# A change to a kernel

A Trainium2 kernel in raw Bass. Each change is traced through the code before it is run; then its result is given, and at the end why.

## The inputs

From the reference program:

~~~python
kernel_name = 'mk_seq_preln_d2_jaxref_r8_1499e8'
~~~

The reference program's inputs, by name, type and shape:

~~~text
L0_attn_hidden_states: float32 [4, 1024, 128]
L0_attn_wq: float32 [128, 128]
L0_attn_bq: float32 [128]
L0_attn_wk: float32 [128, 128]
L0_attn_bk: float32 [128]
L0_attn_wv: float32 [128, 128]
L0_attn_bv: float32 [128]
L0_attn_wo: float32 [128, 128]
L0_attn_bo: float32 [128]
L0_attn_wfq: float32 [128, 128]
L0_attn_bfq: float32 [128]
L0_attn_wfg: float32 [128, 128]
L0_attn_bfg: float32 [128]
L0_attn_up: float32 [16, 1, 8]
L0_attn_uz: float32 [16, 1, 8]
L0_ffn_gate_w: float32 [64, 128]
L0_ffn_gate_b: float32 [64]
L0_ffn_w1: float32 [64, 88, 128]
L0_ffn_w2: float32 [64, 128, 88]
L0_ffn_w3: float32 [64, 88, 128]
L0_ffn_ws1: float32 [176, 128]
L0_ffn_ws2: float32 [128, 176]
L0_ffn_ws3: float32 [176, 128]
L1_attn_ln1_g: float32 [128]
L1_attn_ln1_b: float32 [128]
L1_attn_wq: float32 [128, 128]
L1_attn_wk: float32 [128, 128]
L1_attn_wv: float32 [128, 128]
L1_attn_wo: float32 [128, 128]
L1_attn_bo: float32 [128]
L1_attn_ln2_g: float32 [128]
L1_attn_ln2_b: float32 [128]
L1_attn_w_ff1: float32 [128, 512]
L1_attn_b_ff1: float32 [512]
L1_attn_w_ff2: float32 [512, 128]
L1_attn_b_ff2: float32 [128]
L1_attn_w_d: float32 [128, 128]
L1_attn_b_d: float32 [128]
L1_ffn_router_w: float32 [8, 128]
L1_ffn_gate_w: float32 [8, 128, 256]
L1_ffn_gate_b: float32 [8, 256]
L1_ffn_up_w: float32 [8, 128, 256]
L1_ffn_up_b: float32 [8, 256]
L1_ffn_down_w: float32 [8, 256, 128]
L1_ffn_down_b: float32 [8, 128]
~~~

## The kernel

This version passes the check below. Parts that the changes do not touch are left out, as marked.

~~~python
from contextlib import ExitStack
import concourse.bass as bass
from concourse import mybir
F32 = mybir.dt.float32
F32R = mybir.dt.float32r
BF16 = mybir.dt.bfloat16
I32 = mybir.dt.int32
U32 = mybir.dt.uint32
ALU = mybir.AluOpType
ACT = mybir.ActivationFunctionType
X_AXIS = mybir.AxisListType.X
P = 128
D = 128
B, S = 4, 1024
NT = B * S // P
TB = S // P
H0, DH0 = 16, 8
GH = 4
# ... lines 19 to 21 left out
START = 1
def stand_alone(eng):
    eng.nop(nofuse=True)
class Steps:
    def __init__(self, eng, sem, base=0, alone=False):
        self.eng, self.sem, self.base, self.alone, self.n = eng, sem, base, alone, 0
    def done(self, ins):
        ins.then_inc(self.sem, 1)
        self.n += 1
    def settle(self):
        self.eng.wait_ge(self.sem, self.base + self.n)
        if self.alone:
            stand_alone(self.eng)
    def do(self, ins):
        self.done(ins)
        self.settle()
def project_batches(nc, t, sem, ps):
    ctx = ExitStack()
    with ctx:
        def sb(name, shape, dt=F32):
            return ctx.enter_context(nc.sbuf_tensor(name, shape, dt))
# ... lines 43 to 48 left out
        stats = sb("stats", [P, TB, 6])
        mv = sb("mv", [P, TB, 2])
        rstd = sb("rstd", [P, TB])
# ... lines 52 to 62 left out
        X, qkv, gco = t["X"], t["qkv"], t["gco"]
        first_rows, more_rows = sem("p1_first_rows"), sem("p1_more_rows")
        loaded, st_own, own, rst, trd, turned, xts, act, pe = (sem("p1_" + n) for n in (
# ... lines 66 to 102 left out
        def _(pool):
            pool.memset(half[:], -0.5).then_inc(halfs, 1)
            pool.wait_ge(halfs, 1)
            with pool.Fori(0, B) as b:
                pool.wait_ge(st_own, (b + 1) * STAT_STEPS)
                pool.tensor_tensor(rstd[:], rstd[:], half[:], ALU.pow).then_inc(rst, 1)
# ... lines 109 to 118 left out
            pool.wait_ge(own, 3 + DVE_STEPS)
            build_rows(pool, t, slice(0, TB), 0, Steps(pool, t["rows_steps"]))
        @block.vector
        def _(dve):
            def statistics(b):
                s = Steps(dve, st_own, b * STAT_STEPS, alone=True)
                for i in range(TB):
                    s.done(dve.bn_stats(stats[:, i, :], X[:, b * TB + i, :]))
                s.settle()
                for i in range(TB):
                    last = dve.bn_aggr(mv[:, i, :], stats[:, i, :])
                s.do(last)
                s.do(dve.tensor_scalar(rstd[:], mv[:, :, 1], EPS, None, ALU.add))
                assert s.n == STAT_STEPS
            def normalise(b):
                dve.wait_ge(rst, b + 1)
                for i in range(TB):
                    last = dve.tensor_scalar(xn[:, i, :], X[:, b * TB + i, :], mv[:, i, 0:1],
                                             rstd[:, i:i + 1], ALU.subtract, ALU.mult)
                last.then_inc(trd, 1)
            def body(b, first, last):
# ... lines 140 to 147 left out
                for i in range(TB):
                    dve.wait_ge(tok, b * TB + i + 1)
                    dve.tensor_tensor(qkv[:, b * TB + i, :], ps[4 + i % 2][:, 0:3 * D], biases[:],
                                      ALU.add).then_inc(evac, 1)
# ... lines 152 to 174 left out
        def _(a):
# ... lines 176 to 179 left out
            def body(b, first, last):
                s = Steps(a, act, b * ACT_STEPS)
                a.wait_ge(pe, b * PE_STEPS + 1)
                for c in range(2):
                    s.done(a.activation(qT[:, c * 512:(c + 1) * 512], ps[2 + c][:], ACT.Identity,
                                        bias=cols[:, 0:1]))
                a.wait_ge(pe, b * PE_STEPS + 3)
                a.wait_ge(own, 3 + b * DVE_STEPS + 3)
                for c in range(2):
                    s.done(a.activation(cT[:, c * 512:(c + 1) * 512], ps[2 + c][:], ACT.Tanh,
                                        bias=cbias[:, 1:2]))
                a.wait_ge(own, 3 + b * DVE_STEPS)
# ... lines 192 to 200 left out
        def _(e):
            e.wait_ge(loaded, N_LOADED)
            def turn(b):
                e.wait_ge(trd, b + 1)
                for i in range(TB):
                    last = e.transpose(t["tp"][:, i * P:(i + 1) * P], xn[:, i, :], t["ident"][:])
                last.then_inc(turned, 1)
# ... lines 208 to 213 left out
            def body(b, first, last_batch):
# ... lines 215 to 220 left out
                e.wait_ge(own, 3 + b * DVE_STEPS + 2)
# ... lines 222 to 240 left out
def build_rows(pool, t, tiles, g, s):
# ... lines 242 to 246 left out
    tmp = scaled[:].rearrange("p t (h d) -> p t h d", h=GH)
# ... lines 248 to 280 left out
def attend(nc, t, sem, ps):
    ctx = ExitStack()
    with ctx:
        def sb(name, shape, dt=F32):
            return ctx.enter_context(nc.sbuf_tensor(name, shape, dt))
# ... lines 286 to 326 left out
        NF, NE = len(FIRST), len(batch_events(False))
# ... lines 328 to 341 left out
        def _(sp):
            rows = t["ybuf"].rearrange("(p n) d -> p (n d)", p=P)
            n = rows.shape[1] // zeros.shape[1]
            for i in range(n):
                sp.dma_start(rows[:, bass.ts(i, zeros.shape[1])], zeros[:]).then_inc(zeroed, 16)
# ... lines 347 to 381 left out
        def _(e):
            def turned(b, kind, u, c):
                return START + (b * NG + u) * 4 + (2 if kind == "K" else 0) + c + 1
            def event(b, ev, n):
# ... lines 386 to 407 left out
                else:
# ... lines 409 to 412 left out
                    src = {"Q": qrow, "K": krow, "M": mrow}[kind]
# ... lines 414 to 505 left out
        def _(dve):
            def event(b, ev, n):
# ... lines 508 to 531 left out
                elif kind == "X":
                    h, i, c = at
                    dve.reduce_max(mx[:, i, h, c:c + 1], bank[:], X_AXIS).then_inc(tp_free, 1)
                else:
                    q = qT[u % NG][:, at * 512:(at + 1) * 512]
                    dve.tensor_tensor(q, f32(q), bank[:], ALU.add).then_inc(tp_free, 1)
# ... lines 538 to 547 left out
CH = 4
NC = NT // CH
E0, K0, CAP, I0 = 64, 6, 64, 88
# ... lines 551 to 553 left out
def chunks(eng, body):
    body(0, 0, True, False)
    with eng.Fori(0, NC // 2 - 1) as c2:
        for i in range(2):
            body(2 * c2 + 1 + i, (1 + i) % 2, False, False)
    body(NC - 1, 1, False, True)
# ... lines 560 to 562 left out
        last = dve.tensor_scalar(out[:, k, :], src[:, tile, :], mv[:, 0, bass.ds(tile, 1)],
                                 mv[:, 1, bass.ds(tile, 1)], ALU.subtract, ALU.mult)
    return last
def finish_stats(dve, s, stats, mv, tmp, n):
    s.done(dve.tensor_tensor(mv[:, 0, :], stats[:, :, 1], stats[:, :, 4], ALU.add))
    s.done(dve.tensor_tensor(tmp[:, 0, :], stats[:, :, 1], stats[:, :, 4], ALU.subtract))
    s.do(dve.tensor_tensor(tmp[:, 1, :], stats[:, :, 2], stats[:, :, 5], ALU.add))
    s.done(dve.tensor_scalar(mv[:, 0, :], mv[:, 0, :], 0.5, None, ALU.mult))
    s.done(dve.tensor_scalar(tmp[:, 1, :], tmp[:, 1, :], 1.0 / D, EPS, ALU.mult, ALU.add))
    s.do(dve.scalar_tensor_tensor(out=tmp[:, 0, :], in0=tmp[:, 0, :], scalar=0.25, in1=tmp[:, 0, :],
                                  op0=ALU.mult, op1=ALU.mult))
    s.do(dve.tensor_tensor(mv[:, 1, :], tmp[:, 0, :], tmp[:, 1, :], ALU.add))
STATS_STEPS = 7
def output_projection(nc, t, sem, ps):
    ctx = ExitStack()
    with ctx:
        def sb(name, shape, dt=F32):
            return ctx.enter_context(nc.sbuf_tensor(name, shape, dt))
# ... lines 581 to 583 left out
        stats, tmp = sb("stats3", [P, NT, 6]), sb("tmp3", [P, 2, NT])
        X, att, mv = t["X"], t["att"], t["mv"]
        loaded, biased, taken, turned, turned_sb, proj, added, own, varr = (sem("p3_" + n) for n in (
# ... lines 587 to 596 left out
        def _(pool):
            pool.wait_ge(loaded, 32)
            with pool.Fori(0, NC) as c:
                pool.tensor_tensor(X[:, bass.ds(c * CH, CH), :], X[:, bass.ds(c * CH, CH), :],
                                   bo[:].unsqueeze(1).broadcast_to([P, CH, D]), ALU.add).then_inc(biased, 1)
            pool.wait_ge(own, STATS_STEPS)
            pool.tensor_tensor(mv[:, 1, :], mv[:, 1, :], t["neg_half"][:, 0:NT], ALU.pow).then_inc(varr, 1)
            pool.wait_ge(varr, 1)
        @block.scalar
        def _(a):
            with a.Fori(0, NC // 2) as c2:
                for i in range(2):
                    c = 2 * c2 + i
                    a.wait_ge(turned, START + c)
                    a.activation(ctile[:, i, :, :], att[:, bass.ds(c * CH, CH), :], ACT.Copy).then_inc(taken, 1)
# ... lines 612 to 614 left out
        def _(e):
            e.wait_ge(loaded, 32)
            with e.Fori(0, NC // 2) as c2:
                for i in range(2):
# ... lines 619 to 624 left out
                    e.wait_ge(added, START + c)
# ... lines 626 to 630 left out
        def _(dve):
            with dve.Fori(0, NC // 2) as c2:
                for i in range(2):
# ... lines 634 to 636 left out
                    xc = X[:, bass.ds(c * CH, CH), :]
                    dve.tensor_tensor(xc, xc, ps[2 + i][:].rearrange("p (k d) -> p k d", k=CH),
                                      ALU.add).then_inc(added, 1)
                    dve.wait_ge(added, START + c + 1)
                    for k in range(CH):
                        dve.bn_stats(stats[:, c * CH + k, :], X[:, c * CH + k, :]).then_inc(t["stat_sem"], 1)
            dve.wait_ge(t["stat_sem"], NT)
            finish_stats(dve, Steps(dve, own), stats, mv, tmp, NT)
def gate_and_shared(nc, t, sem, ps):
    ctx = ExitStack()
    with ctx:
        def sb(name, shape, dt=F32):
            return ctx.enter_context(nc.sbuf_tensor(name, shape, dt))
# ... lines 650 to 663 left out
        X, mv, keys = t["X"], t["mv"], t["keys"]
        (loaded, norm, turned, turned_sb, up, sil, hrd, down, gat, ex, own, kt, stored, ysum) = (
            sem("p4_" + n) for n in ("loaded", "x_normed", "turned", "turned_copied", "up_done", "silu_done",
                                     "hidden_ready", "down_done", "gate_done", "exp_done", "dve_steps",
                                     "keys_turned", "rows_stored", "z_added"))
# ... lines 669 to 673 left out
        def _(sp):
            for counter in (stored, hrd, ysum, kt, t["keys_in"]):
                sp.sem_inc(counter, START)
            for dst, src in ((gw[:], "gate_wT"), (ws1[:], "ws1T"), (ws3[:], "ws3T"), (ws2[:], "ws2T"),
                             (tokv[:], "tokv")):
                sp.dma_start(dst, t[src]).then_inc(loaded, 16)
            sp.dma_start(gb[:], t["gate_b0"].partition_broadcast(P)).then_inc(loaded, 16)
            with sp.Fori(0, NC // 2) as c2:
                for i in range(2):
                    c = 2 * c2 + i
                    sp.wait_ge(own, FIRST + (c + 1) * DVE_STEPS)
                    sp.dma_start(rows[c], xrow[:, i, :, :]).then_inc(stored, 16)
            sp.wait_ge(stored, START + 16 * NC)
        @block.scalar
        def _(a):
            def exponentials(c, i):
                a.wait_ge(own, FIRST + c * DVE_STEPS + 2)
                a.activation(xrow[:, i, :, D:D + E0], sc[:], ACT.Exp).then_inc(ex, 1)
            def body(c, i, first, last):
                a.wait_ge(up, c + 1)
                a.wait_ge(hrd, START + c)
                a.activation(silu[:], t["bank23"][0:I0, :], ACT.Silu).then_inc(sil, 1)
                if not last:
                    exponentials(c + 1, 1 - i)
# ... lines 698 to 700 left out
        def _(e):
            e.wait_ge(loaded, 16 * 6)
            def turn(c, i):
                e.wait_ge(norm, c + 1)
                for k in range(CH):
                    last = e.transpose(ps[0][:, k * P:(k + 1) * P], xrow[:, i, k, 0:D], t["ident"][:])
                last.then_inc(turned, 1)
            def gate(c, i, first=False):
                e.wait_ge(turned_sb, c + 1)
                if not first:
                    e.wait_ge(own, FIRST + (c - 1) * DVE_STEPS + 2)
# ... lines 712 to 716 left out
            def turn_keys(c):
                e.wait_ge(own, FIRST + (c + 1) * DVE_STEPS)
# ... lines 719 to 723 left out
            def down_rows(c, i):
                e.wait_ge(hrd, START + c + 1)
                e.wait_ge(ysum, START + c)
# ... lines 727 to 754 left out
        def _(dve):
# ... lines 756 to 761 left out
            def normalise(c, i):
                normalise_chunk(dve, xrow[:, i, :, 0:D], X, mv, c).then_inc(norm, 1)
# ... lines 764 to 799 left out
            def finish(c):
# ... lines 801 to 804 left out
                xc = X[:, bass.ds(c * CH, CH), :]
                dve.tensor_tensor(xc, xc, ps[6][:].rearrange("p (k d) -> p k d", k=CH),
                                  ALU.add).then_inc(ysum, 1)
            def body(c, i, first, last):
                if not last:
                    if not first:
                        dve.wait_ge(stored, START + 16 * c)
                    normalise(c + 1, 1 - i)
                picks(c, i, first)
                if not last:
                    turned_rows(c + 1, 1 - i)
                hidden(c, i)
                if not last:
                    logits(c + 1, 1 - i)
                if not first:
                    finish(c - 1)
                if last:
                    finish(c)
# ... lines 823 to 826 left out
            dve.wait_ge(t["keys_in"], START + NC)
def pick_slots(nc, t, sem, ps):
    ctx = ExitStack()
    with ctx:
        def sb(name, shape, dt=F32):
            return ctx.enter_context(nc.sbuf_tensor(name, shape, dt))
# ... lines 833 to 835 left out
        first = sb("firstk", [P, CAP])
# ... lines 837 to 840 left out
        own, turned = sem("p5_dve_steps"), sem("p5_turned")
# ... lines 842 to 865 left out
        def _(e):
            e.wait_ge(own, t["pick_steps"] - 5)
            e.transpose(ps[0][0:CAP, 0:E0], found[:], t["ident"][0:E0, 0:E0]).then_inc(turned, 1)
def routed_experts(nc, t, sem, ps):
    ctx = ExitStack()
    with ctx:
        def sb(name, shape, dt=F32):
            return ctx.enter_context(nc.sbuf_tensor(name, shape, dt))
# ... lines 874 to 889 left out
        (ixr, dxr, gth, turned, turned_sb, up, sil, hrd, down, own, sct, freed, yrd) = (
            sem("p6_" + n) for n in (
                "index_ready", "target_ready", "gathered", "turned", "turned_copied", "up_done",
                "silu_done", "hidden_ready", "down_done", "dve_steps", "scattered", "scatter_over",
                "y_ready"))
# ... lines 895 to 906 left out
        def _(sp):
            for counter in (up, down, yrd, hrd, freed):
                sp.sem_inc(counter, START)
            def body(g, i, before, last, pair):
                if before >= 2:
                    sp.wait_ge(up, START + g - 1)
                sp.dma_start(w1[:, i, :], t["w1T"][:, bass.ds(g * EG * I0, EG * I0)]).then_inc(w13[i], 16)
                sp.dma_start(w3[:, i, :], t["w3T"][:, bass.ds(g * EG * I0, EG * I0)]).then_inc(w13[i], 16)
                if before >= 2:
                    sp.wait_ge(down, START + g - 1)
                sp.dma_start(w2[:, i, :], t["w2T"][:, bass.ds(g * EG * D, EG * D)]).then_inc(wd[i], 16)
            groups(sp, body)
        @block.gpsimd
        def _(pool):
            def gather(g, i, before):
                if before:
                    pool.wait_ge(gth, g * 16 * GT)
                if before >= 2:
                    pool.wait_ge(turned, g - 1)
                    pool.wait_ge(own, (g - 1) * DVE_STEPS)
                stand_alone(pool)
                pool.tensor_copy(sidx[i][:], gidx[:, bass.ds(g * GT, GT)]).then_inc(ixr, 1)
# ... lines 929 to 935 left out
            def scatter(g, i, before):
# ... lines 937 to 939 left out
                pool.wait_ge(own, (g + 1) * DVE_STEPS)
                stand_alone(pool)
                pool.tensor_copy(didx[i][:], dst[:, bass.ds(g * GT, GT)]).then_inc(dxr, 1)
# ... lines 943 to 950 left out
            def body(g, i, before, last, pair):
                if not last:
                    gather(g + 1, 1 - i, before + 1)
                if before:
                    scatter(g - 1, 1 - i, before - 1)
                if last:
                    scatter(g, i, before)
# ... lines 958 to 966 left out
        def _(e):
            def turn(g, i):
                e.wait_ge(gth, (g + 1) * 16 * GT)
                for k in range(GT):
                    last = e.transpose(ps[0][:, k * P:(k + 1) * P], xg[i][:, k, 0:D], t["ident"][:])
                last.then_inc(turned, 1)
# ... lines 973 to 981 left out
            def body(g, i, before, last_group, pair):
                e.wait_ge(turned_sb, g + 1)
                e.wait_ge(w13[i], (pair + 1) * 32)
                e.wait_ge(hrd, START + g)
                for w, bank in ((w1, 1), (w3, 2)):
                    for x in range(EG):
                        last = e.matmul(ps[bank][0:I0, x * CAP:(x + 1) * CAP],
                                        w[:, i, x * I0:(x + 1) * I0], xT[:, x * CAP:(x + 1) * CAP],
                                        start=True, stop=True)
                last.then_inc(up, 1)
                if before:
                    down_rows(g - 1, 1 - i, pair if i else pair - 1)
                if last_group:
                    down_rows(g, i, pair)
                else:
                    turn(g + 1, 1 - i)
            turn(0, 0)
            groups(e, body)
        @block.vector
        def _(dve):
            def addresses(g, i, before):
                s = Steps(dve, own, g * DVE_STEPS)
# ... lines 1004 to 1006 left out
                for k in range(GT):
                    v = xg[i][:, k, D:ROW].rearrange("p (a e) -> p a e", a=2)
                    for o in range(2):
                        h = slice(o * CAP, (o + 1) * CAP)
                        s.done(dve.tensor_copy(sr[h, i, k, :], v[h, :, bass.ds(g * EG + 2 * k + o, 1)]
                                               .squeeze(2)))
                s.settle()
                s.do(dve.tensor_tensor(sr[:, i, :, 0], sr[:, i, :, 0], full[:, bass.ds(g * GT, GT)], ALU.mult))
                d = dst[:, bass.ds(g * GT, GT)]
                s.do(dve.scalar_tensor_tensor(out=d, in0=tok[:, bass.ds(g * GT, GT)],
                                              scalar=float(K0), in1=sr[:, i, :, 1], op0=ALU.mult,
                                              op1=ALU.add))
                s.do(dve.scalar_tensor_tensor(out=d, in0=full[:, bass.ds(g * GT, GT)],
                                              scalar=-8.0, in1=d, op0=ALU.mult, op1=ALU.add))
                s.do(dve.tensor_scalar(d, d, 7.0, None, ALU.add))
# ... lines 1022 to 1025 left out
            def results(g, i):
                dve.wait_ge(freed, START + g)
                dve.wait_ge(down, START + g + 1)
                dve.tensor_tensor(yo[i][:], ps[3][:].rearrange("p (k d) -> p k d", k=GT),
                                  sr[:, i, :, 0].unsqueeze(2).broadcast_to([P, GT, D]),
                                  ALU.mult).then_inc(yrd, 1)
            def body(g, i, before, last, pair):
                dve.wait_ge(sil, g + 1)
                dve.tensor_tensor(hid[:, i, :], silu[:], ps[2][0:I0, :], ALU.mult).then_inc(hrd, 1)
                if before:
                    results(g - 1, 1 - i)
                if last:
                    results(g, i)
                else:
                    addresses(g + 1, 1 - i, before + 1)
                    turned_rows(g + 1)
# ... lines 1042 to 1048 left out
def rstd_of(pool, t, own, steps, ready):
    pool.wait_ge(own, steps)
    pool.tensor_tensor(t["mv"][:, 1, :], t["mv"][:, 1, :], t["neg_half"][:, 0:NT], ALU.pow).then_inc(ready, 1)
def expert_weights(nc, t, sb, sem):
    NF = F1 // P
# ... lines 1054 to 1071 left out
        pool.wait_ge(w["split"], 2)
    w["load"], w["do_split"] = load, split
    return w
def combine(nc, t, sem, ps):
    ctx = ExitStack()
    with ctx:
        def sb(name, shape, dt=F32):
# ... lines 1079 to 1085 stand in the diff
        summed, added, stat, own, var1, nrm = (sem("p7_" + n) for n in (
            "summed", "added", "stats", "dve_steps", "rstd_ready", "normed"))
        block = ctx.enter_context(nc.Block())
        y = t["ybuf"].rearrange("(c k p s) d -> c p k (s d)", k=CH, p=P, s=K0)
        @block.sync
        def _(sp):
            sp.sem_inc(summed, START)
            def load(c, i):
                sp.dma_start(yk[:, i, :, :], y[c]).then_inc(ld[i], 16)
            for c in range(YB):
                load(c, c)
            with sp.Fori(1, NC // YB) as c4:
                for i in range(YB):
                    c = YB * c4 + i
                    sp.wait_ge(summed, START + c - YB + 1)
                    load(c, i)
            t["w7"]["load"](sp)
        @block.gpsimd
        def _(pool):
            rstd_of(pool, t, own, STATS_STEPS, var1)
            rstd_of(pool, t, own, 2 * STATS_STEPS, var1)
# ... lines 1107 to 1134 stand in the diff
    ctx = ExitStack()
    with ctx:
        def sb(name, shape, dt=F32):
            return ctx.enter_context(nc.sbuf_tensor(name, shape, dt))
        CB = TB // CH
        assert CB == 2
        W = CH * P
# ... lines 1142 to 1147 left out
        ktok, vtok = sb("ktok", [P, TB, D]), sb("vtok", [P, NT, D])
# ... lines 1149 to 1154 left out
        stats, tmp = sb("stats8", [P, NT, 6]), sb("tmp8", [P, 2, NT])
        XO, mv = t["XO"], t["mv"]
        ld, nrm, biased, stat, rst, own2, q_own, k_own, added = (sem("p8_" + n) for n in (
            "loaded", "normed", "xo_biased", "stats", "rstd_ready", "stat_steps", "q_steps", "k_steps",
            "added"))
# ... lines 1160 to 1167 left out
        def batches(eng, body):
            body(0, True, False)
            with eng.Fori(1, B - 1) as b:
# ... lines 1171 to 1173 left out
        def _(sp):
            for counter in (k_copied, v_copied, q_copied, added):
                sp.sem_inc(counter, START)
            for dst, n in ((wk[:], "l1_wk"), (wqv[:, 0:D], "l1_wq"), (wqv[:, D:2 * D], "l1_wv"),
                           (wo[:], "l1_wo"), (block32[:], "block32")):
                sp.dma_start(dst, t[n]).then_inc(ld, 16)
            sp.dma_start(bo[:], t["l1_bo"].partition_broadcast(P)).then_inc(ld, 16)
            for i, n in enumerate(("ln1_g", "ln1_b")):
                sp.dma_start(lncol[:, i:i + 1], t[n].rearrange("(p a) -> p a", a=1)).then_inc(ld, 16)
        LOADED = 16 * 8
        @block.gpsimd
        def _(pool):
            t["w7"]["do_split"](pool)
            pool.wait_ge(ld, LOADED)
            with pool.Fori(0, B) as b:
                pool.wait_ge(nrm, (b + 1) * CB)
                xc = XO[:, bass.ds(b * TB, TB), :]
                pool.tensor_tensor(xc, xc, bo[:].unsqueeze(1).broadcast_to([P, TB, D]), ALU.add)\
                    .then_inc(biased, 1)
            rstd_of(pool, t, own2, STATS_STEPS, rst)
            pool.wait_ge(rst, 1)
        @block.tensor
        def _(e):
            e.wait_ge(ld, LOADED)
            def turn(c, i):
                e.wait_ge(nrm, c + 1)
                for k in range(CH):
                    last = e.transpose(ps[0][:, k * P:(k + 1) * P], h[:, i, k, :], t["ident"][:])
                last.then_inc(turned, 1)
# ... lines 1203 to 1218 left out
            def turn_k(b):
                e.wait_ge(k_exp, b + 1)
                e.wait_ge(added, START + b * CB)
# ... lines 1222 to 1245 left out
            def body(b, first, last):
                project(b * CB, 0)
                turn(b * CB + 1, 1)
                if not first:
                    turn_q(b * CB - 1)
                    turn_k(b - 1)
                    context(b - 1)
                project(b * CB + 1, 1)
                if not first:
                    apply(b - 1)
                if not last:
                    turn(b * CB + 2, 0)
                turn_q(b * CB)
                if not first:
                    output(b - 1)
# ... lines 1261 to 1268 left out
        def _(a):
            a.wait_ge(ld, LOADED)
# ... lines 1271 to 1274 left out
            def copy_k(c):
                a.wait_ge(kmm, c + 1)
                a.activation(kT[:, bass.ds(c * W, W)], ps[1][:], ACT.Copy).then_inc(k_copied, 1)
# ... lines 1278 to 1285 left out
            def copy_q(c):
                a.wait_ge(q_turned, c + 1)
                a.activation(qT[:, bass.ds(c * W, W)], ps[4][:], ACT.Copy).then_inc(q_copied, 1)
# ... lines 1289 to 1318 left out
            copy_q(NC - 1)
# ... lines 1320 to 1322 left out
        def _(dve):
            dve.wait_ge(ld, LOADED)
            def normalise(c, i):
                normalise_chunk(dve, h[:, i, :, :], XO, mv, c).then_inc(nrm, 1)
            def less_maxima(c):
                s = Steps(dve, q_own, c * Q_STEPS)
                dve.wait_ge(qvm, c + 1)
                v = [ps[2 + j][:].rearrange("p (k w h d) -> p k w h d", k=2, w=2, h=H1) for j in range(2)]
                for j in range(2):
                    last = dve.reduce_max(qm[:, j * 2 * H1:(j + 1) * 2 * H1]
                                          .rearrange("p (k h) -> p k h", k=2), v[j][:, :, 0, :, :], X_AXIS)
                s.do(last)
                for j in range(2):
                    for k in range(2):
                        m = qm[:, (2 * j + k) * H1:(2 * j + k + 1) * H1]
                        last = dve.tensor_tensor(
                            qs[:, 2 * j + k, :].rearrange("p (h d) -> p h d", h=H1), v[j][:, k, 0, :, :],
                            m.unsqueeze(2).broadcast_to([P, H1, DH1]), ALU.subtract)
                s.done(last)
            def softmax_q(c, first=False):
                s = Steps(dve, q_own, c * Q_STEPS + 2)
                dve.wait_ge(q_exp, c + 1)
                q4 = qe[:].rearrange("p k (h d) -> p (k h) d", h=H1)
                s.do(dve.reduce_sum(qd[:], q4, X_AXIS))
# ... lines 1347 to 1349 left out
                s.done(dve.tensor_tensor(qn[:].rearrange("p k (h d) -> p (k h) d", h=H1), q4,
                                         qd[:].unsqueeze(2).broadcast_to([P, CH * H1, DH1]), ALU.mult))
            def maxima_k(b):
                s = Steps(dve, k_own, b * K_STEPS)
                dve.wait_ge(k_copied, START + (b + 1) * CB)
                s.do(dve.reduce_max(km[:, 0:1], kT[:, bass.ds(b * S, S)], X_AXIS))
                s.done(dve.tensor_scalar(km[:, 1:2], km[:, 0:1], -KSCALE, None, ALU.mult))
            def context(b):
                s = Steps(dve, k_own, b * K_STEPS + 2)
# ... lines 1359 to 1362 left out
            def add(b):
                dve.wait_ge(projected, b + 1)
                dve.wait_ge(biased, b + 1)
                for c in range(CB):
                    xc = XO[:, bass.ds(b * TB + c * CH, CH), :]
                    dve.tensor_tensor(xc, xc, ps[6 + c][:].rearrange("p (k d) -> p k d", k=CH),
                                      ALU.add).then_inc(added, 1)
                dve.wait_ge(added, START + (b + 1) * CB)
                for k in range(TB):
                    dve.bn_stats(stats[:, b * TB + k, :], XO[:, b * TB + k, :]).then_inc(stat, 1)
            def body(b, first, last):
# ... lines 1374 to 1376 left out
                if not last:
                    dve.wait_ge(turned, b * CB + 1)
                    normalise(b * CB + 2, 0)
# ... lines 1380 to 1383 left out
                if not last:
                    dve.wait_ge(turned, b * CB + 2)
                    normalise(b * CB + 3, 1)
                softmax_q(b * CB + 1)
                if not first:
                    add(b - 1)
            normalise(0, 0)
            normalise(1, 1)
# ... lines 1392 to 1394 left out
            add(B - 1)
            dve.wait_ge(stat, NT)
            finish_stats(dve, Steps(dve, own2), stats, mv, tmp, NT)
def feed_forward(nc, t, sem, ps):
    ctx = ExitStack()
    with ctx:
        def sb(name, shape, dt=F32):
            return ctx.enter_context(nc.sbuf_tensor(name, shape, dt))
        NF = FF // P
        wf1, wf2, wd = sb("wf1", [P, FF]), sb("wf2", [P, NF, D]), sb("wd", [P, D])
        lncol, bf1 = sb("ln2col", [P, 2]), sb("bf1", [P, NF])
        bf2, bd = sb("bf2", [P, D]), sb("bd", [P, D])
        h, hT = sb("h2", [P, 2, CH, D]), sb("h2T", [P, 2, CH * P])
# ... lines 1408 to 1414 stand in the diff
                "loaded", "normed", "turned", "turned_copied", "ff1_done", "gelu_done", "ff2_done",
                "y_summed", "y_turned", "y_copied", "wd_done", "x_added", "stats", "dve_steps",
                "rstd_ready", "y_biased", "x_biased"))
        block = ctx.enter_context(nc.Block())
        @block.sync
        def _(sp):
            for counter in (ysum, yts, xs, gl, f2, turned, yturned):
                sp.sem_inc(counter, START)
            for dst, n in ((wf1[:], "w_ff1"), (wd[:], "w_d")):
                sp.dma_start(dst, t[n]).then_inc(ld, 16)
            sp.dma_start(wf2[:], t["w_ff2"].rearrange("(f p) d -> p f d", p=P)).then_inc(ld, 16)
            sp.dma_start(bf1[:], t["b_ff1"]).then_inc(ld, 16)
            sp.dma_start(bf2[:], t["b_ff2"].partition_broadcast(P)).then_inc(ld, 16)
            sp.dma_start(bd[:], t["b_d"].partition_broadcast(P)).then_inc(ld, 16)
            for i, n in enumerate(("ln2_g", "ln2_b")):
                sp.dma_start(lncol[:, i:i + 1], t[n].rearrange("(p a) -> p a", a=1)).then_inc(ld, 16)
        LOADED = 16 * 8
# ... lines 1432 to 1448 stand in the diff
            def turn(c, i):
                e.wait_ge(nrm, c + 1)
                for k in range(CH):
                    last = e.transpose(ps[0][:, k * P:(k + 1) * P], h[:, i, k, :], t["ident"][:])
                last.then_inc(turned, 1)
            def back(c, i, between=None):
                e.wait_ge(gl, START + (c + 1) * NF)
                e.wait_ge(ysum, START + c)
# ... lines 1457 to 1463 left out
                e.wait_ge(ysum, START + c + 1)
# ... lines 1465 to 1474 left out
            def body(c, i, first, last):
                e.wait_ge(hts, c + 1)
                for n in range(NF):
                    if not first:
                        e.wait_ge(gl, START + (c - 1) * NF + n + 1)
                    e.matmul(ps[1 + n][:], wf1[:, n * P:(n + 1) * P], hT[:, i, :], start=True,
                             stop=True).then_inc(f1, 1)
                following = lambda: None if last else turn(c + 1, 1 - i)
                if first:
                    following()
                else:
                    back(c - 1, 1 - i, following)
                if last:
                    back(c, i)
            turn(0, 0)
            chunks(e, body)
        @block.scalar
        def _(a):
            a.wait_ge(ld, LOADED)
            def turned_rows(c, i):
                a.wait_ge(turned, START + c + 1)
                a.activation(hT[:, i, :], ps[0][:], ACT.Identity, bias=lncol[:, 1:2],
# ... lines 1497 to 1500 left out
            def body(c, i, first, last):
                if not first:
                    a.wait_ge(f2, START + c - 1)
                for n in range(NF):
                    a.wait_ge(f1, c * NF + n + 1)
                    a.activation(f[:, i, n, :], ps[1 + n][:], ACT.Gelu_apprx_tanh,
                                 bias=bf1[:, n:n + 1]).then_inc(gl, 1)
                if not last:
                    turned_rows(c + 1, 1 - i)
                if not first:
                    turned_sums(c - 1)
                if last:
                    turned_sums(c)
            turned_rows(0, 0)
            chunks(a, body)
        @block.vector
        def _(dve):
            def normalise(c, i):
                dve.wait_ge(turned, START + c - 1)
                normalise_chunk(dve, h[:, i, :, :], XO, mv, c).then_inc(nrm, 1)
            def back(c, i):
                dve.wait_ge(f2, START + c + 1)
                dve.wait_ge(yb_r, c + 1)
                dve.wait_ge(yturned, START + c)
                dve.tensor_tensor(y[:], ps[5][:].rearrange("p (k d) -> p k d", k=CH), yb[:, i, :, :],
                                  ALU.add).then_inc(ysum, 1)
                dve.wait_ge(d1, c + 1)
                dve.wait_ge(xb_r, c + 1)
                xc = X[:, bass.ds(c * CH, CH), :]
                dve.tensor_tensor(xc, xc, ps[7][:].rearrange("p (k d) -> p k d", k=CH),
                                  ALU.add).then_inc(xs, 1)
# ... lines 1532 to 1537 stand in the diff
                if not first:
                    back(c - 1, 1 - i)
                if last:
# ... lines 1541 to 1548 stand in the diff
        def sb(name, shape, dt=F32):
            return ctx.enter_context(nc.sbuf_tensor(name, shape, dt))
        NF = F1 // P
        w = t["w7"]
        wdn = w["down7"]
        gate, upw = ([w[n + "_high"], w[n + "_low"]] for n in ("gate7", "up7"))
        rw = sb("rw", [P, E1])
# ... lines 1556 to 1565 left out
        X, mv = t["X"], t["mv"]
        ld, nrm, turned, xts, xls, own, ex, rt, pt, ptr, db, ini, gu, sl, hd, dn, ac, st = (
# ... lines 1568 to 1573 left out
        UN = E1 * NF
# ... lines 1575 to 1577 left out
        def _(sp):
            for counter in (hd, turned, st, ac, ini, rt):
                sp.sem_inc(counter, START)
            sp.dma_start(rw[:], t["router_wT"]).then_inc(ld, 16)
            for dst, n in ((bg, "gate_b1"), (bu, "up_b1")):
                sp.dma_start(dst[:].rearrange("p e n -> p (e n)"), t[n]).then_inc(ld, 16)
            sp.dma_start(bdn[:], t["down_b1"]).then_inc(ld, 16)
            with sp.Fori(0, NC // 2) as c2:
                for i in range(2):
                    c = 2 * c2 + i
                    sp.wait_ge(ac, START + (c + 1) * ADDS)
                    sp.dma_start(out[c], acc[:, i, :, :]).then_inc(st, 16)
            sp.wait_ge(st, START + 16 * NC)
        LOADED = 16 * 4
        @block.tensor
        def _(e):
            e.wait_ge(ld, LOADED)
            def turn(c, i):
                e.wait_ge(nrm, c + 1)
                e.wait_ge(ini, START + c)
                for k in range(CH):
                    last = e.transpose(ps[0][:, k * P:(k + 1) * P], xf[:, k, :], t["ident"][:])
                last.then_inc(turned, 1)
            def router(c, i):
                e.wait_ge(xts, 2 * c + 1)
                for k in range(CH):
                    last = e.matmul(ps[1][:, k * E1:(k + 1) * E1], xT[:, k * P:(k + 1) * P], rw[:],
                                    start=True, stop=True)
                last.then_inc(rt, 1)
            def turn_weights(c, i):
                e.wait_ge(own, (c + 1) * DVE_STEPS)
                stand_alone(e)
                for k in range(CH):
                    last = e.transpose(ps[6][0:E1, k * P:(k + 1) * P], pw[:, i, k, :], t["ident"][:])
                last.then_inc(pt, 1)
            def bias(c, i):
                e.wait_ge(ptr, c + 1)
                e.wait_ge(xts, 2 * c + 2)
                for k in range(CH):
                    last = e.matmul(ps[0][:, k * D:(k + 1) * D], pT[:, k * P:(k + 1) * P], bdn[:],
                                    start=True, stop=True)
                last.then_inc(db, 1)
            def down(c, x):
                e.wait_ge(hd, START + c * UN + (x + 1) * NF)
# ... lines 1622 to 1627 left out
            def body(c, i, first, last_chunk):
                for x in range(E1):
                    for n in range(NF):
                        u = x * NF + n
                        if u == 0:
                            e.wait_ge(xls, c + 1)
                        e.wait_ge(hd, START + c * UN + max(u - 1, 0))
                        for bank, wt in ((2, gate), (3, upw)):
                            terms = ((0, xh), (0, xl), (1, xh))
                            for j, (part, rows) in enumerate(terms):
# ... lines 1638 to 1643 stand in the diff
                            elif u == 4:
                                router(c + 1, 1 - i)
                            elif u == 14:
                                turn_weights(c + 1, 1 - i)
                            elif u == 15:
                                bias(c + 1, 1 - i)
                    if x:
                        down(c, x - 1)
                    elif not first:
# ... lines 1653 to 1660 stand in the diff
            a.wait_ge(ld, LOADED)
            def turned_rows(c, i):
                a.wait_ge(turned, START + c + 1)
                a.wait_ge(rt, START + c)
                a.activation(xT[:], ps[0][:], ACT.Copy).then_inc(xts, 1)
                a.activation(xh[:, i, :], ps[0][:], ACT.Copy).then_inc(xts, 1)
            def exponentials(c):
                a.wait_ge(own, c * DVE_STEPS + 2)
                a.activation(prob[:], sc[:], ACT.Exp).then_inc(ex, 1)
            def body(c, i, first, last_chunk):
                for u in range(UN):
                    a.wait_ge(gu, c * UN + u + 1)
# ... lines 1673 to 1685 stand in the diff
            dve.wait_ge(ld, LOADED)
            def bc(ap):
                return ap.unsqueeze(2).broadcast_to([P, CH, E1])
            def route(c, i, u, first=False):
                at = {1: 0, 4: 0, 6: 0, 9: 2, 10: 5, 11: 5 + CH, 12: 7 + CH, 13: 8 + 2 * CH}
                s = Steps(dve, own, c * DVE_STEPS + at.get(u, 0), alone=True)
                if u == 1:
                    dve.wait_ge(turned, START + c)
                    normalise_chunk(dve, xf, X, mv, c).then_inc(nrm, 1)
                elif u == 4:
# ... lines 1696 to 1698 left out
                elif u == 6:
                    dve.wait_ge(rt, START + c + 1)
                    lg = ps[1][:, 0:CH * E1].rearrange("p (k e) -> p k e", k=CH)
                    s.do(dve.reduce_max(mx[:], lg, X_AXIS))
                    s.do(dve.tensor_tensor(sc[:], lg, bc(mx[:]), ALU.subtract))
                elif u == 9:
                    dve.wait_ge(ex, c + 1)
                    s.do(dve.reduce_sum(mx[:], prob[:], X_AXIS))
                    s.do(dve.reciprocal(mx[:], mx[:]))
                    s.do(dve.tensor_tensor(prob[:], prob[:], bc(mx[:]), ALU.mult))
                elif u == 10:
# ... lines 1710 to 1712 left out
                elif u == 11:
                    s.do(dve.tensor_tensor(mx[:], top[:, :, 0], top[:, :, 1], ALU.add))
                    s.done(dve.tensor_scalar(mx[:], mx[:], 1e-9, None, ALU.add))
                elif u == 12:
# ... lines 1717 to 1720 left out
                elif u == 13:
# ... lines 1722 to 1725 left out
                elif u == 14:
                    dve.wait_ge(pt, c + 1)
                    dve.tensor_copy(pT[:], ps[6][0:E1, :]).then_inc(ptr, 1)
                elif u == 15:
# ... lines 1730 to 1732 left out
                    dve.tensor_tensor(acc[:, i, :, :], X[:, bass.ds(c * CH, CH), :],
                                      ps[0][:].rearrange("p (k d) -> p k d", k=CH),
                                      ALU.add).then_inc(ini, 1)
            def add_expert(c, i, x):
                dve.wait_ge(dn, c * E1 + x + 1)
                for k in range(CH):
# ... lines 1739 to 1742 left out
                    dve.scalar_tensor_tensor(out=acc[:, i, k, :], in0=ps[7][:, k * D:(k + 1) * D],
                                             scalar=pw[:, i, k, x:x + 1], in1=acc[:, i, k, :],
                                             op0=ALU.mult, op1=ALU.add).then_inc(ac, 1)
            def body(c, i, first, last_chunk):
                for x in range(E1):
                    for n in range(NF):
                        u = x * NF + n
                        dve.wait_ge(sl, c * UN + u + 1)
# ... lines 1751 to 1756 stand in the diff
                        add_expert(c, i, x - 1)
                    elif not first:
# ... lines 1759 to 1765 stand in the diff
    with ExitStack() as ctx:
        def sb(name, shape, dt=F32, c=ctx):
            return c.enter_context(nc.sbuf_tensor(name, shape, dt))
        def sem(name):
            return ctx.enter_context(nc.semaphore(name))
        psum = ctx.enter_context(nc.psum_tensor("psum", [P, 4096], F32))
# ... lines 1772 to 1777 left out
        t["X"] = sb("X", [P, NT, D])
        t["mv"] = sb("mv_all", [P, 2, NT])
        t["neg_half"] = sb("neg_half", [P, NT])
# ... lines 1781 to 1783 left out
        with nc.Block() as block:
# ... lines 1785 to 1789 left out
            def _(pool):
                pool.memset(t["neg_half"][:], -0.5)
        t["ident"] = ident
        with ExitStack() as c:
            t["qkv"] = sb("qkv", [P, NT, 3 * D], F32, c)
            t["att"] = t["qkv"][:, :, 0:D]
            with ExitStack() as c2:
                t["gco"] = sb("gco", [P, NT, 2, H0], F32, c2)
                attention_buffers(t, lambda n, shape, dt=F32: sb(n, shape, dt, c2), sem)
# ... lines 1799 to 1801 left out
        with ExitStack() as c:
            for n, dt in (("slotv", F32), ("tok", F32), ("full", F32), ("gidx", I32)):
                t[n] = sb(n, [P, E0 // 2], dt, c)
            with ExitStack() as c2:
                t["keys"] = sb("keys", [E0, N_TOK], F32, c2)
# ... lines 1807 to 1809 left out
        t["XO"] = sb("XO", [P, NT, D])
# ... lines 1811 to 1815 left out
def constants(np):
# ... lines 1817 to 1821 left out
    return {
# ... lines 1823 to 1826 left out
        "tokv": (N_TOK - P * np.arange(NT)[None] - part[:, None]).astype(np.float32),
    }
def kernel(**inputs):
# ... lines 1830 to 1860 left out
    t["ybuf"] = nc.dram_tensor("pick_rows", (N_TOK * K0, D), F32, kind="Internal").ap()
# ... lines 1862 to 1864 left out
~~~

## The check

Each version is built for the chip and then run in the instruction-level simulator with its race detector on. The run must end, and the outputs must be finite and agree with the reference within bounds. A version can fail by a data race, a semaphore race, a deadlock, NaN or inf, wrong values, a read of memory that it has not written, or a refusal by the build. The simulator fills memory that was never written with NaN and refuses most reads of bytes that still belong to an earlier tile. The race detector takes semaphore waits and drains, with what follows from them, as order. Queue order serves between TensorE's matmuls and transposes, except in the row-tile case below; on another engine it does not order a compute instruction's write after an earlier compute instruction's read, whatever the distance. It also counts as data races, when nothing orders them, two engines on one PSUM bank and 32-partition quadrant, reads included; two matmuls from different row tiles of one tiling mode into one bank and quadrant; and two Pool instructions in which different Q7 cores both read or both write the same 16 partitions, the cores being counted from each operand's start partition. A wait on an engine's compute instruction covers its earlier compute instructions. Most reads of SBUF or PSUM bytes last written under another tensor's name are refused, padding included.

## Change 1, to the kernel above

~~~diff
--- before.py
+++ after.py
@@ -1079,7 +1079,7 @@
             return ctx.enter_context(nc.sbuf_tensor(name, shape, dt))
         YB = 4
         yk = sb("yk", [P, YB, CH, K0 * D])
-        ysum = sb("ysumt", [P, CH, D])
+        ysum = sb("ysumt", [P, 2, CH, D])
         stats, tmp = sb("stats7", [P, NT, 6]), sb("tmp7", [P, 2, NT])
         X, XO, mv = t["X"], t["XO"], t["mv"]
         ld = [sem(f"p7_rows_loaded_{i}") for i in range(YB)]
@@ -1107,28 +1107,40 @@
             pool.wait_ge(var1, 2)
         @block.vector
         def _(dve):
-            with dve.Fori(0, NC // YB) as c4:
+            def statistics(src, c, done):
+                for k in range(CH):
+                    dve.bn_stats(stats[:, c * CH + k, :], src[:, c * CH + k, :]).then_inc(done, 1)
+            def add(c, i, count, first=False):
+                dve.wait_ge(ld[i], count)
+                for k in range(CH):
+                    last = dve.reduce_sum(ysum[:, i % 2, k, :], yk[:, i, k, :].rearrange("p (s d) -> p d s", s=K0),
+                                          X_AXIS)
+                last.then_inc(summed, 1)
+                if not first:
+                    dve.wait_ge(added, c)
+                    statistics(X, c - 1, stat)
+                dve.wait_ge(summed, START + c + 1)
+                xc = X[:, bass.ds(c * CH, CH), :]
+                dve.tensor_tensor(xc, xc, ysum[:, i % 2, :, :], ALU.add).then_inc(added, 1)
+            for c in range(YB):
+                add(c, c, 16, first=c == 0)
+            with dve.Fori(1, NC // YB) as c4:
                 for i in range(YB):
-                    c = YB * c4 + i
-                    dve.wait_ge(ld[i], (c4 + 1) * 16)
-                    for k in range(CH):
-                        last = dve.reduce_sum(ysum[:, k, :], yk[:, i, k, :].rearrange("p (s d) -> p d s", s=K0),
-                                              X_AXIS)
-                    last.then_inc(summed, 1)
-                    dve.wait_ge(summed, START + c + 1)
-                    xc = X[:, bass.ds(c * CH, CH), :]
-                    dve.tensor_tensor(xc, xc, ysum[:], ALU.add).then_inc(added, 1)
-                    dve.wait_ge(added, c + 1)
-                    for k in range(CH):
-                        dve.bn_stats(stats[:, c * CH + k, :], X[:, c * CH + k, :]).then_inc(stat, 1)
+                    add(YB * c4 + i, i, (c4 + 1) * 16)
+            dve.wait_ge(added, NC)
+            statistics(X, NC - 1, stat)
             dve.wait_ge(stat, NT)
             finish_stats(dve, Steps(dve, own), stats, mv, tmp, NT)
             dve.wait_ge(var1, 1)
-            with dve.Fori(0, NC) as c:
+            def normalise(c):
                 normalise_chunk(dve, XO[:, bass.ds(c * CH, CH), :], X, mv, c).then_inc(nrm, 1)
-                dve.wait_ge(nrm, c + 1)
-                for k in range(CH):
-                    dve.bn_stats(stats[:, c * CH + k, :], XO[:, c * CH + k, :]).then_inc(stat, 1)
+            normalise(0)
+            with dve.Fori(1, NC) as c:
+                normalise(c)
+                dve.wait_ge(nrm, c)
+                statistics(XO, c - 1, stat)
+            dve.wait_ge(nrm, NC)
+            statistics(XO, NC - 1, stat)
             dve.wait_ge(stat, 2 * NT)
             finish_stats(dve, Steps(dve, own, STATS_STEPS), stats, mv, tmp, NT)
 def linear_attention(nc, t, sem, ps):
@@ -1408,7 +1420,7 @@
         f = sb("f2", [P, 2, NF, CH * P])
         y, yT = sb("y2", [P, CH, D]), sb("y2T", [P, CH * P])
         yb = sb("yb2", [P, 2, CH, D])
-        stats, tmp = sb("stats9", [P, NT, 6]), sb("tmp9", [P, 2, NT])
+        stats, tmp = sb("stats9", [P, NT, 6]), sb("tmp9", [P, 2, CH])
         X, XO, mv = t["X"], t["XO"], t["mv"]
         ld, nrm, turned, hts, f1, gl, f2, ysum, yturned, yts, d1, xs, stat, own, rst, yb_r, xb_r = (
             sem("p9_" + n) for n in (
@@ -1432,17 +1444,23 @@
         @block.gpsimd
         def _(pool):
             pool.wait_ge(ld, LOADED)
-            with pool.Fori(0, NC // 2) as c2:
-                for i in range(2):
-                    c = 2 * c2 + i
-                    cs = bass.ds(c * CH, CH)
-                    pool.wait_ge(ysum, START + c)
-                    pool.tensor_tensor(yb[:, i, :, :], XO[:, cs, :],
-                                       bf2[:].unsqueeze(1).broadcast_to([P, CH, D]), ALU.add).then_inc(yb_r, 1)
-                    pool.tensor_tensor(X[:, cs, :], X[:, cs, :],
-                                       bd[:].unsqueeze(1).broadcast_to([P, CH, D]), ALU.add).then_inc(xb_r, 1)
-            rstd_of(pool, t, own, STATS_STEPS, rst)
-            pool.wait_ge(rst, 1)
+            def rstd(c):
+                v = mv[:, 1, bass.ds(c * CH, CH)]
+                pool.wait_ge(own, (c + 1) * STATS_STEPS)
+                pool.tensor_tensor(v, v, t["neg_half"][:, 0:CH], ALU.pow).then_inc(rst, 1)
+            def body(c, i, first, last):
+                cs = bass.ds(c * CH, CH)
+                pool.wait_ge(ysum, START + c)
+                pool.tensor_tensor(yb[:, i, :, :], XO[:, cs, :],
+                                   bf2[:].unsqueeze(1).broadcast_to([P, CH, D]), ALU.add).then_inc(yb_r, 1)
+                pool.tensor_tensor(X[:, cs, :], X[:, cs, :],
+                                   bd[:].unsqueeze(1).broadcast_to([P, CH, D]), ALU.add).then_inc(xb_r, 1)
+                if not first:
+                    rstd(c - 1)
+                if last:
+                    rstd(c)
+            chunks(pool, body)
+            pool.wait_ge(rst, NC)
         @block.tensor
         def _(e):
             e.wait_ge(ld, LOADED)
@@ -1532,6 +1550,10 @@
                 dve.wait_ge(xs, START + c + 1)
                 for k in range(CH):
                     dve.bn_stats(stats[:, c * CH + k, :], X[:, c * CH + k, :]).then_inc(stat, 1)
+                dve.wait_ge(stat, (c + 1) * CH)
+                cs = bass.ds(c * CH, CH)
+                finish_stats(dve, Steps(dve, own, c * STATS_STEPS, alone=True), stats[:, cs, :],
+                             mv[:, :, cs], tmp, CH)
             def body(c, i, first, last):
                 if not last:
                     normalise(c + 1, 1 - i)
@@ -1541,8 +1563,6 @@
                     back(c, i)
             normalise_chunk(dve, h[:, 0, :, :], XO, mv, 0).then_inc(nrm, 1)
             chunks(dve, body)
-            dve.wait_ge(stat, NT)
-            finish_stats(dve, Steps(dve, own), stats, mv, tmp, NT)
 def experts_of_two(nc, t, sem, ps):
     ctx = ExitStack()
     with ctx:
@@ -1638,6 +1658,10 @@
                                 m = e.matmul(ps[bank + 2 * (u % 2)][:], wt[part][:, x, n * P:(n + 1) * P],
                                              rows[:, i, :], start=(j == 0), stop=(j == len(terms) - 1))
                         m.then_inc(gu, 1)
+                        if first and u == 2:
+                            turn_weights(c, i)
+                        if first and u == 3:
+                            bias(c, i)
                         if not last_chunk:
                             if u == 2:
                                 turn(c + 1, 1 - i)
@@ -1653,8 +1677,8 @@
                         down(c - 1, E1 - 1)
                 if last_chunk:
                     down(c, E1 - 1)
-            for step in (turn, router, turn_weights, bias):
-                step(0, 0)
+            turn(0, 0)
+            router(0, 0)
             chunks(e, body)
         @block.scalar
         def _(a):
@@ -1673,13 +1697,14 @@
                     a.wait_ge(hd, START + c * UN + max(u - 1, 0))
                     a.activation(sil[:, u % 2, :], ps[2 + 2 * (u % 2)][:], ACT.Silu,
                                  bias=bg[:, u // NF, u % NF:u % NF + 1]).then_inc(sl, 1)
+                    if first and u == 0:
+                        exponentials(c)
                     if not last_chunk:
                         if u == 2:
                             turned_rows(c + 1, 1 - i)
                         elif u == 7:
                             exponentials(c + 1)
             turned_rows(0, 0)
-            exponentials(0)
             chunks(a, body)
         @block.vector
         def _(dve):
@@ -1751,6 +1776,9 @@
                         dve.scalar_tensor_tensor(out=hid[:, x % 2, n, :], in0=ps[3 + 2 * (u % 2)][:],
                                                  scalar=bu[:, x, n:n + 1], in1=sil[:, u % 2, :],
                                                  op0=ALU.add, op1=ALU.mult).then_inc(hd, 1)
+                        if first and u < 4:
+                            for v in ((6,), (9, 10, 11, 12, 13), (14,), (15,))[u]:
+                                route(c, i, v, first=True)
                         if not last_chunk:
                             route(c + 1, 1 - i, u)
                     if x:
@@ -1759,7 +1787,7 @@
                         add_expert(c - 1, 1 - i, E1 - 1)
                 if last_chunk:
                     add_expert(c, i, E1 - 1)
-            for u in range(UN):
+            for u in (1, 4):
                 route(0, 0, u, first=True)
             chunks(dve, body)
 def network(nc, t):
~~~

### Trace

1. The diff, in order.
- combine: `ysumt` goes from [P, CH, D] to [P, 2, CH, D]. The DVE loop is split into `statistics`, `add` and `normalise`, and statistics run one chunk late, on `summed`, `added`, `stat`, `nrm`.
- feed_forward, buffers: `tmp9` shrinks to [P, 2, CH].
- feed_forward, Pool: the loop becomes `chunks`, with `rstd(c)` per chunk on `own`, `rst`, `mv`.
- feed_forward, DVE: `finish_stats` runs per chunk on `stats[:, cs, :]` and `mv[:, :, cs]`, and the final call is removed.
- experts_of_two, TensorE: `turn_weights(0)` and `bias(0)` move from the prologue to u == 2 and u == 3 of the first body (banks 6 and 0, `pt`, `db`).
- experts_of_two, ACT: `exponentials(0)` moves to u == 0.
- experts_of_two, DVE: the prologue keeps u = 1 and 4. Routes 6, 9 to 13, 14 and 15 follow hidden units 0, 1, 2 and 3.

2. combine, reuse of `ysum`. Can `reduce_sum` of chunk c overwrite slot i % 2 while the add of c-2 still reads it? Chunk 2 writes slot 0, last read by the add of chunk 0. `add(1)` ran `dve.wait_ge(added, 1)`, which covers that add. In the middle, chunk 5 reuses slot 1 of chunk 3, and `add(4)` waited for `added` >= 4. The parity of i is the parity of c since YB is 4. Closed by the `added` wait one call earlier.

3. combine, data into and out of the add. `summed` >= START + c + 1 covers the four reductions of chunk c. The Fori begins at c4 = 1, c = 4, count 32, matching the second load of each slot. Chunk 31 does not exist: NT = 32, CH = 4, NC = 8, so the last is c = 7 at c4 = 1. The tail waits `added` >= 8 and takes chunk 7's statistics, giving `stat` = 32 = NT. The loader waits `summed` >= START + c - 3, the reduction that last read that slot.

4. combine, second half. `normalise(0)`, then c = 1..7: normalise c, wait `nrm` >= c, statistics of c-1. At c = 1 the value 1 proves chunk 0 written. After the loop `nrm` >= 8 precedes chunk 7's statistics and also ends all reads of `mv` before the second `finish_stats` writes it. `stat` reaches 64. The old values in `stats` were read under `own` waits before `var1`. Nothing is open here. The extra 2 KiB is small.

5. feed_forward, `mv`. Normalisation reads the XO statistics in `mv`, while `finish_stats` now writes X statistics into it chunk by chunk. Can the write for chunk c hit a read not finished? The write of chunk c comes in `back(c)`, after `dve.wait_ge(f2, START + c + 1)`. That count needs gelu of chunk c, hence `hts`, `turned` and TensorE's `nrm` wait >= c+1, which is the increment of the normalisation that read chunk c. Later normalisations read other columns. Closed by the `nrm` to `f2` chain.

6. feed_forward, steps and scratch. `finish_stats` makes 7 increments, STATS_STEPS, so bases are 0, 7, ..., 49. The seventh is a `do`, so `tmp` is free before the next chunk. `stat` >= (c+1)*4 precedes each. Pool's `rstd(c)` waits `own` >= 7(c+1), reads what step 7 wrote, and `neg_half` is written at the start. Pool's last wait is `rst` >= 8.

7. feed_forward, a cycle between Pool and DVE? Pool body 1 waits `ysum` >= START + 1 from `back(0)`, does its adds, then waits `own` >= 7. `back(0)` needs `yb_r` >= 1 and `xb_r` >= 1, both from Pool body 0. In the last body `rstd(7)` waits 56, and `back(7)` needs `yb_r` = `xb_r` = 8, issued before it. No cycle.

8. experts_of_two, early exchange. DVE's route 6 waits `rt` >= START + 1, given by the prologue's `router(0)`. ACT's `exponentials(0)` at u == 0 waits `own` >= 2 from route 6, which needs `sl` >= 1, incremented just before on ACT. Route 9 at u == 1 waits `ex` >= 1, available. Route 13 brings the chunk's steps to an end, and `turn_weights(0)` on TensorE waits `own` >= DVE_STEPS. TensorE reaches it after unit 2's matmuls, which wait only `hd` >= START + 1. So far all proceed.

9. experts_of_two, TensorE at u == 2 of body 0. The printed order is `turn_weights(c, i)` under `first and u == 2`, then, as `chunks` calls `body(0, 0, True, False)`, `turn(c + 1, 1 - i)`. That `turn(1, 1)` contains `e.wait_ge(nrm, c + 1)`, i.e. 2, and `e.wait_ge(ini, START + c)`, i.e. 2. Who supplies these? `nrm` = 2 comes from route(1, u = 1) at DVE's u == 1, whose `turned` >= 2 is met by `turn(0)`. For `ini`, sync gives START = 1. The other printed increment is the `acc` addition in `elif u == 15`, one per chunk.

10. When does DVE reach route(0, 15)? The tuple indexed by u places `(15,)` at u == 3. Before it DVE must pass `dve.wait_ge(sl, c * UN + u + 1)` = 4. ACT's fourth `sl` needs `a.wait_ge(gu, 4)`. The fourth `gu` is TensorE's unit 3, which stands after `turn(1, 1)` in its stream. Also that route reads `ps[0]`, the result of `bias(0)`, which TensorE issues only after unit 3.

11. Could `ini` be 2 from elsewhere? The steady scheme gives one increment per chunk: `turn(2)` in body 1 waits START + 2, met by chunks 0 and 1. In the old prologue DVE ran route(0, 15) before `chunks`, so `turn(1)` found 2. Lines 1730 to 1732 are left out, but they sit inside the same u == 15 branch and cannot run sooner. TensorE waits for DVE's u == 3, DVE for ACT's, ACT for TensorE's unit 3. The cycle closes with `ini` at 1.

12. Weighing. The combine and feed_forward rewrites hold on the printed waits. The expert stage stops on every schedule in the first body, at TensorE's `ini` wait after unit 2, with no earlier fault visible. The forecast is a hang.

Verdict before the run: it deadlocks (chance of passing: 3 in 100).

### Result

The version deadlocked.

~~~text
DeadlockException: Deadlock detected!
simulate(): machine quiescent with 27 timeline(s) still parked — deadlock:
  core 0 I-12782: parked on SemWait { wait: SyncWait { sync_type: semaphore, id: 237, ant_name: Some("p10_acc_begun"), wait_mode: sem_ge_imm, wait_value: Some(2), wait_reg: None }, receive_overhead_ns: 29 }
  core 0 I-13765: parked on SemWait { wait: SyncWait { sync_type: semaphore, id: 228, ant_name: Some("p10_turned"), wait_mode: sem_ge_imm, wait_value: Some(3), wait_reg: None }, receive_overhead_ns: 4 }
  core 0 I-14130: parked on SemWait { wait: SyncWait { sync_type: semaphore, id: 239, ant_name: Some("p10_silu_done"), wait_mode: sem_ge_imm, wait_value: Some(4), wait_reg: None }, receive_overhead_ns: 7 }
[cut]
~~~

## Trying a fix

Step 11 holds: `p10_acc_begun` parked at 2 is `turn(1, 1)`, `p10_turned` at 3 is ACT's `turned_rows(1)`, `p10_silu_done` at 4 is DVE's u == 3. Bias and route 15 must finish by unit 2; moving `turn(1, 1)` alone would leave ACT parked before unit 3.

~~~diff
--- before.py
+++ after.py
@@ -1661,5 +1661,4 @@
                         if first and u == 2:
                             turn_weights(c, i)
-                        if first and u == 3:
                             bias(c, i)
                         if not last_chunk:
@@ -1777,6 +1776,6 @@
                                                  scalar=bu[:, x, n:n + 1], in1=sil[:, u % 2, :],
                                                  op0=ALU.add, op1=ALU.mult).then_inc(hd, 1)
-                        if first and u < 4:
-                            for v in ((6,), (9, 10, 11, 12, 13), (14,), (15,))[u]:
+                        if first and u < 3:
+                            for v in ((6,), (9, 10, 11, 12, 13), (14, 15))[u]:
                                 route(c, i, v, first=True)
                         if not last_chunk:
~~~

After unit 2 TensorE issues `turn_weights(0)`, `bias(0)` and `turn(1, 1)`. DVE, needing only `sl` 3, answers with `ptr` and then `ini` 2. ACT receives `turned` 3 and goes on to unit 3. Bank 0 stays ordered by `ptr`, `db` and `ini`, and no count changes. The remaining risk is a wait in a left-out line, or a race elsewhere in the change that the deadlock hid. That risk looks small. Chance of passing: 88 in 100.

The patched version passed the check.

The run confirms that the two hunks together cure the fault; neither was tried alone, and the patched version was not run on a chip. The prologue work stays in the first body, but `turn_weights(0)`, `bias(0)` and routes 14 and 15 lose their one-unit spacing. "must finish by unit 2" is too strong: by the printed code, delaying both `turn(1, 1)` and `turned_rows(1)` until after unit 3 and `bias(0)` would also break this cycle. "needing only `sl` 3" omits `pt` and `db`. The wait on `db` is not printed: that route 15 waits for it, and so the order on bank 0, rests on left-out lines 1730 to 1732 and on the run. "Step 11 holds" is right about the cycle, but not about what ACT waits for, which is `turned` 3.

## Why change 1 failed

The rule comes from the code: each engine's stream runs in order, and a counted wait placed in it holds back everything behind it. So an increment that such a wait needs may not depend on work behind that wait, by way of any engine. Before the change the prologue ran all of `route(0, ...)`, so `ini` was already 2 when the first body reached `turn(1, 1)`. These are real semaphore waits, so a chip would hang too (not run there).

The trace in hindsight. The forecast was right. Step 9 decided it by finding `turn(1, 1)` at `ini` 2 against a supply of 1; step 10 tied the supply to the fourth `sl`. Step 10 is true in "ACT's fourth `sl` needs `a.wait_ge(gu, 4)`" but incomplete: ACT parks before that wait, at `turned` >= 3 in `turned_rows(1)`. Step 11 is false in "ACT for TensorE's unit 3" as what ACT waits for: it waits for `turn(1, 1)`. The unit 3 dependence exists, but it is a second cycle behind the parked one, and TensorE's own blocked `turn(1, 1)` closes both. The patched version bears out the outcome of steps 2 to 7: combine and feed_forward are unchanged there and pass in the simulator. Step 11 is right that left-out lines 1730 to 1732 cannot help, since they sit inside the printed u == 15 branch.

To carry over. When prologue work of one chunk moves into the first loop body, list every engine's counted waits that the moved work feeds, those of the prefetch for the next chunk included. Check that no count such a wait needs depends, through any stream, on work that stands behind that wait.
